# A change to a kernel

A Trainium2 kernel in Tile. Each change is traced through the code before it is run; then its result is given, and at the end why.

## The inputs

The reference program's inputs, by name, type and shape:

~~~text
x: float32 [4, 1024, 512]
ctx_1024: float32 [4, 1024, 512]
L0_xattn_Wq: float32 [512, 512]
L0_xattn_Wk: float32 [512, 512]
L0_xattn_Wv: float32 [512, 512]
L0_xattn_bv: float32 [512]
L0_xattn_Wo: float32 [512, 512]
L0_xattn_bo: float32 [512]
L0_ffn_controller: float32 [512, 32, 4]
L0_ffn_f1: float32 [512, 32, 4, 32]
L0_ffn_bias: float32 [32, 4, 32]
L0_ffn_f2: float32 [32, 4, 32, 512]
~~~

## The kernel

This version passes the check below.

~~~python
import math
from collections import deque
from contextlib import ExitStack
import concourse.bass as bass
import concourse.tile as tile
from concourse import mybir
from concourse.bass import ds, ts
from concourse.masks import make_identity
from concourse._compat import with_exitstack
F32 = mybir.dt.float32
BF16 = mybir.dt.bfloat16
AF = mybir.ActivationFunctionType
ALU = mybir.AluOpType
AX = mybir.AxisListType
PSUM = bass.MemoryType.PSUM
P = 128
EPS = 1e-5
NEG = -3.0e38
def layernorm_stats(nc, pool, x, n, eps_exp):
    stats = pool.tile([P, n, 6], F32, tag="ln_stats", name="ln_stats")
    mv = pool.tile([P, n, 2], F32, tag="ln_mv", name="ln_mv")
    rstd = pool.tile([P, n], F32, tag="ln_rstd", name="ln_rstd")
    for i in range(n):
        nc.vector.bn_stats(stats[:, i, :], x[:, i, :])
        nc.vector.bn_aggr(mv[:, i, :], stats[:, i, :])
    nc.vector.tensor_scalar_add(rstd, mv[:, :, 1], EPS)
    nc.gpsimd.tensor_tensor(rstd, rstd, eps_exp[:, :n], ALU.pow)
    return mv, rstd
@with_exitstack
def attention_phase(ctx: ExitStack, tc, consts, x, ctxT, wqT, wkT, wvT, bv, woT, bo, x2_dram):
    nc = tc.nc
    ident, ident16, mhalf = consts
    B, D, S = ctxT.shape
    HD = 32
    NC = D // P
    NT = S // P
    R = P // HD
    HS = 512
    scale = 1.0 / math.sqrt(HD)
    NU = B * NC
    wpool = ctx.enter_context(tc.tile_pool(name="attn_w", bufs=1))
    cpool = ctx.enter_context(tc.tile_pool(name="attn_ctx", bufs=3))
    kvpool = ctx.enter_context(tc.tile_pool(name="attn_kv", bufs=3))
    qpool = ctx.enter_context(tc.tile_pool(name="attn_q", bufs=2))
    ppool = ctx.enter_context(tc.tile_pool(name="attn_p", bufs=7))
    apool = ctx.enter_context(tc.tile_pool(name="attn_acc", bufs=3))
    spool = ctx.enter_context(tc.tile_pool(name="attn_small", bufs=2))
    opool = ctx.enter_context(tc.tile_pool(name="attn_out", bufs=2))
    ps_s = ctx.enter_context(tc.tile_pool(name="ps_s", bufs=3, space=PSUM))
    ps_av = ctx.enter_context(tc.tile_pool(name="ps_av", bufs=1, space=PSUM))
    ps_m = ctx.enter_context(tc.tile_pool(name="ps_m", bufs=1, space=PSUM))
    weights = {}
    def load_weight(key, src):
        w = wpool.tile([P, NC, D], F32, tag=f"w_{key}", name=f"w_{key}")
        nc.sync.dma_start(w, src.rearrange("(c p) n -> p c n", p=P))
        weights[key] = w
    cts, xnTs = {}, {}
    def load_ctx(b, half):
        ct = cpool.tile([P, NC, HS], F32, tag="ct", name=f"ct_{b}_{half}")
        nc.sync.dma_start(ct, ctxT[b, :, ts(half, HS)].rearrange("(c p) t -> p c t", p=P))
        cts[b, half] = ct
    x_t = x.rearrange("b (h t p) d -> b h p t d", p=P, t=4)
    def ln_steps(b):
        held = {}
        def begin(half):
            if half == 0:
                xnTs[b] = qpool.tile([P, NC, S], F32, tag="xnT", name=f"xnT_{b}", bufs=1)
            xt = qpool.tile([P, 4, D], F32, tag="xt", name=f"xt_{b}_{half}", bufs=1)
            nc.sync.dma_start(xt, x_t[b, half])
            held[half] = (xt, *layernorm_stats(nc, spool, xt, 4, mhalf))
        def step(t):
            half, i = divmod(t, 4)
            if i == 0:
                begin(half)
            xt, mv, rstd = held[half]
            xn = qpool.tile([P, D], F32, tag="xn", name=f"xn_{b}_{t}")
            nc.vector.tensor_scalar(
                xn, xt[:, i, :], mv[:, i, 0:1], rstd[:, i : i + 1], ALU.subtract, ALU.mult
            )
            px = ps_m.tile([P, NC, P], F32, tag="pm", name=f"px_{b}_{t}")
            for c in range(NC):
                nc.tensor.transpose(px[:, c, :], xn[:, ts(c, P)], ident)
            nc.scalar.copy(xnTs[b][:, :, ts(t, P)], px)
        return [lambda t=t: step(t) for t in range(NT)]
    ks, vs, qs = {}, {}, {}
    def kq_steps(u):
        b, hc = divmod(u, NC)
        def k_step(half):
            if half == 0:
                ks[u] = kvpool.tile([P, S], F32, tag="kT", name=f"kT_{u}")
            pk = ps_m.tile([P, HS], F32, tag="pm", name=f"pk_{u}_{half}")
            for c in range(NC):
                nc.tensor.matmul(
                    pk, lhsT=weights["k"][:, c, ts(hc, P)], rhs=cts[b, half][:, c, :],
                    start=(c == 0), stop=(c == NC - 1),
                )
                yield
            nc.scalar.copy(ks[u][:, ts(half, HS)], pk)
        def q_step(half):
            if half == 0:
                qs[u] = kvpool.tile([P, S], F32, tag="qT", name=f"qT_{u}")
            pq = ps_m.tile([P, HS], F32, tag="pm", name=f"pq_{u}_{half}")
            for c in range(NC):
                nc.tensor.matmul(
                    pq, lhsT=weights["q"][:, c, ts(hc, P)], rhs=xnTs[b][:, c, ts(half, HS)],
                    start=(c == 0), stop=(c == NC - 1),
                )
                yield
            nc.scalar.activation(qs[u][:, ts(half, HS)], pq, AF.Copy, scale=scale)
        return [q_step(0), k_step(0), q_step(1), k_step(1)]
    def v_steps(u):
        b, hc = divmod(u, NC)
        def v_step(half):
            if half == 0:
                vs[u] = kvpool.tile([P, NT, P], F32, tag="v", name=f"v_{u}", bufs=2)
            pv = ps_m.tile([P, 4, P], F32, tag="pm", name=f"pv_{u}_{half}")
            for t in range(4):
                for c in range(NC):
                    nc.tensor.matmul(
                        pv[:, t, :], lhsT=cts[b, half][:, c, ts(t, P)],
                        rhs=weights["v"][:, c, ts(hc, P)],
                        start=(c == 0), stop=(c == NC - 1),
                    )
                yield
            nc.vector.tensor_tensor(
                vs[u][:, ts(half, 4), :], pv,
                bv_sb[:, ts(hc, P)].unsqueeze(1).to_broadcast([P, 4, P]), ALU.add,
            )
        return [v_step(0), v_step(1)]
    atTs = {}
    def o_steps(b):
        def o_step(t):
            xt = opool.tile([P, D], F32, tag="xr", name=f"xr_{b}_{t}")
            nc.sync.dma_start(xt, x[b, ts(t, P), :])
            nc.gpsimd.tensor_tensor(xt, xt, bo_sb, ALU.add)
            po = ps_m.tile([P, D], F32, tag="pm", name=f"po_{b}_{t}")
            for c in range(NC):
                nc.tensor.matmul(
                    po, lhsT=atTs[b * NC + c][:, ts(t, P)], rhs=weights["o"][:, c, :],
                    start=(c == 0), stop=(c == NC - 1),
                )
                yield
            x2 = opool.tile([P, D], F32, tag="x2", name=f"x2_{b}_{t}")
            nc.vector.tensor_tensor(x2, po, xt, ALU.add)
            nc.gpsimd.dma_start(x2_dram[ds(b * S + t * P, P), :], x2)
        return [o_step(t) for t in range(NT)]
    masks = []
    for name, base in (("first", 0), ("strict", -1)):
        m = wpool.tile([P, P], BF16, tag=f"mask_{name}", name=f"mask_{name}")
        nc.gpsimd.memset(m, 0.0)
        nc.gpsimd.affine_select(
            out=m, in_=m, compare_op=ALU.is_ge, fill=NEG, base=base,
            pattern=[[-(P + 2), P]], channel_multiplier=P + 1,
        )
        masks.append(m)
    ones16 = wpool.tile([P, P], BF16, tag="ones16", name="ones16")
    nc.gpsimd.memset(ones16, 1.0)
    pick = wpool.tile([P, 4, HD], F32, tag="pick", name="pick")
    spread = wpool.tile([P, 4, P], F32, tag="spread", name="spread")
    nc.gpsimd.memset(pick, 0.0)
    for g in range(4):
        for m in range(g, HD, 4):
            nc.gpsimd.memset(pick[:, g, m : m + 1], 1.0)
        nc.vector.tensor_copy(
            spread[:, g, :].rearrange("p (r m) -> p r m", m=HD),
            ident.rearrange("p (r m) -> p r m", m=HD)[:, :, g : g + 1].to_broadcast([P, R, HD]),
        )
    mxs_tiles = []
    for n in range(2):
        m = wpool.tile([P, 4, R, HD], BF16, tag=f"mxs{n}", name=f"mxs{n}")
        nc.vector.memset(m, 0.0)
        mxs_tiles.append(m)
    nms, mxTs = {}, {}
    pieces = [(i, c0, min(HS, (i + 1) * P - c0)) for i in range(NT) for c0 in range(0, (i + 1) * P, HS)]
    def score_piece(u, k):
        i, c0, n = pieces[k]
        kT, qT = ks[u], qs[u]
        half = i // 4
        if (u, half) not in nms:
            nms[u, half] = spool.tile([P, 2, 4, R], F32, tag=f"nm{half}", name=f"nm_{u}_{half}")
        nm = nms[u, half]
        scs = [
            ps_s.tile([P, 2, HS], F32, tag="sc", name=f"sc_{u}_{k}_{g}") for g in range(2)
        ]
        diag = c0 + n == (i + 1) * P
        for r in range(R):
            rr = ds(r * HD, HD)
            nc.tensor.matmul(
                scs[r // 2][:, r % 2, :n], lhsT=qT[rr, ts(i, P)], rhs=kT[rr, ds(c0, n)],
                start=True, stop=not diag,
            )
        if diag:
            for r in range(R):
                nc.tensor.matmul(
                    scs[r // 2][:, r % 2, ds(n - P, P)], lhsT=ident16,
                    rhs=masks[0 if i == 0 else 1], start=False, stop=True,
                )
        for g in range(2):
            nc.vector.tensor_reduce(
                nm[:, c0 // HS, i % 4, ts(g, 2)], scs[g][:, :, :n], AX.X, ALU.max, negate=True
            )
    def split_maxima(u, half):
        nm = nms.pop((u, half))
        if half == 1:
            nc.vector.tensor_tensor(nm[:, 0], nm[:, 0], nm[:, 1], ALU.min)
        mxs = mxs_tiles[half]
        n = nm[:, 0]
        nc.vector.tensor_copy(mxs[:, :, :, 0], n)
        rest = spool.tile([P, 4, R], F32, tag="rest", name=f"rest_{u}_{half}")
        nc.vector.tensor_tensor(rest, n, mxs[:, :, :, 0], ALU.subtract)
        nc.vector.tensor_copy(mxs[:, :, :, 1], rest)
        nc.vector.tensor_tensor(rest, rest, mxs[:, :, :, 1], ALU.subtract)
        nc.vector.tensor_copy(mxs[:, :, :, 2], rest)
        pt = ps_m.tile([P, 4, P], BF16, tag="pm", name=f"pmx_{u}_{half}")
        for i in range(4):
            nc.tensor.transpose(pt[:, i, :], mxs[:, i].rearrange("p r m -> p (r m)"), ident16)
        mxT = spool.tile([P, HS], BF16, tag=f"mxT{half}", name=f"mxT_{u}_{half}")
        nc.vector.tensor_copy(mxT, pt.rearrange("p i q -> p (i q)"))
        mxTs[u, half] = mxT
    blocks = [(h, j) for h in range(2) for j in range(4 * (h + 1))]
    prs, accs, avs = {}, {}, {}
    def first_query(h, j):
        return max(0, j - 4 * h) * P
    def key_block(u, k):
        h, j = blocks[k]
        kT, qT, mxT = ks[u], qs[u], mxTs[u, h]
        q0 = first_query(h, j)
        n = HS - q0
        scs = [
            ps_s.tile([P, 2, HS], F32, tag="sc", name=f"st_{u}_{k}_{g}") for g in range(2)
        ]
        for r in range(R):
            rr = ds(r * HD, HD)
            nc.tensor.matmul(
                scs[r // 2][:, r % 2, :n], lhsT=kT[rr, ts(j, P)],
                rhs=qT[rr, ds(h * HS + q0, n)], start=True, stop=False,
            )
        for r in range(R):
            rr = ds(r * HD, HD)
            nc.tensor.matmul(
                scs[r // 2][:, r % 2, :n], lhsT=ones16[rr, :], rhs=mxT[rr, ds(q0, n)],
                start=False, stop=True,
            )
        prs[u, k] = []
        for g in range(2):
            pr = ppool.tile([P, 2, HS], F32, tag="pr", name=f"pr_{u}_{k}_{g}")
            nc.scalar.activation(pr[:, :, :n], scs[g][:, :, :n], AF.Exp)
            if j >= 4 * h:
                d = pr[:, :, :P]
                nc.gpsimd.affine_select(
                    out=d, in_=d, compare_op=ALU.is_ge, fill=0.0, base=0 if j == 0 else -1,
                    pattern=[[0, 2], [P + 1, P]], channel_multiplier=-(P + 2),
                )
            prs[u, k].append(pr)
        for g, engine in ((0, nc.vector), (1, nc.gpsimd)):
            pr = prs[u, k][g]
            if j == 1:
                acc = apool.tile([P, 2, HS], F32, tag="acc", name=f"acc_{u}_{h}_{g}")
                accs[u, h, g] = acc
                before = prs[u, k - 1][g]
                if q0:
                    engine.tensor_copy(acc[:, :, :q0], before[:, :, :q0])
                engine.tensor_tensor(acc[:, :, q0:], before[:, :, q0:], pr[:, :, :n], ALU.add)
            elif j > 1:
                acc = accs[u, h, g][:, :, q0:]
                engine.tensor_tensor(acc, acc, pr[:, :, :n], ALU.add)
    def weigh_values(u, k):
        h, j = blocks[k]
        q0 = first_query(h, j)
        last = 4 * (h + 1) - 1
        if j == 0:
            avs[u, h] = ps_av.tile([P, HS], F32, tag="av", name=f"av_{u}_{h}")
        pr = prs[u, k]
        for r in range(R):
            rr = ds(r * HD, HD)
            nc.tensor.matmul(
                avs[u, h][rr, q0:], lhsT=vs[u][:, j, rr], rhs=pr[r // 2][:, r % 2, : HS - q0],
                start=(j == 0), stop=(j == last),
            )
        if j == last:
            raw = opool.tile([P, HS], F32, tag="raw", name=f"raw_{u}_{h}")
            nc.scalar.copy(raw, avs.pop((u, h)))
            avs[u, h] = raw
        if k:
            prs.pop((u, k - 1), None)
    def normalize(u, h):
        pd = ps_m.tile([P, P], F32, tag="pm", name=f"pd_{u}_{h}")
        for g in range(4):
            for r in range(R):
                nc.tensor.matmul(
                    pd[ds(r * HD, HD), :], lhsT=pick[:, g, :],
                    rhs=accs[u, h, r // 2][:, r % 2, ts(g, P)],
                    start=(g == 0), stop=(g == 3),
                )
        rd = spool.tile([P, P], F32, tag="rd", name=f"rd_{u}_{h}")
        nc.vector.reciprocal(rd, pd)
        yield True
        pb = ps_m.tile([P, 4, P], F32, tag="pm", name=f"pb_{u}_{h}")
        for g in range(4):
            nc.tensor.matmul(pb[:, g, :], lhsT=spread[:, g, :], rhs=rd, start=True, stop=True)
        if h == 0:
            atTs[u] = opool.tile([P, S], F32, tag="atT", name=f"atT_{u}", bufs=5)
        nc.vector.tensor_tensor(
            atTs[u][:, ts(h, HS)], avs.pop((u, h)), pb.rearrange("p g q -> p (g q)"), ALU.mult
        )
    fill, due = deque(), deque()
    def run(steps):
        for step in steps:
            if callable(step):
                step()
            else:
                for _ in step:
                    pass
    def some(count):
        if due and next(due[0], None) is None:
            due.popleft()
        while count > 0 and fill:
            step = fill[0]
            if callable(step):
                fill.popleft()()
                count -= 1
            else:
                try:
                    next(step)
                    count -= 1
                except StopIteration:
                    fill.popleft()
    load_weight("q", wqT)
    ln0 = ln_steps(0)
    run(ln0[:1])
    load_ctx(0, 0)
    load_weight("k", wkT)
    load_ctx(0, 1)
    load_weight("v", wvT)
    bv_sb = wpool.tile([P, D], F32, tag="bv", name="bv_sb")
    nc.sync.dma_start(bv_sb, bv.partition_broadcast(P))
    bo_sb = wpool.tile([P, D], F32, tag="bo", name="bo_sb")
    nc.sync.dma_start(bo_sb, bo.partition_broadcast(P))
    load_weight("o", woT)
    run(ln0[1:])
    run(kq_steps(0))
    STEPS = len(blocks)
    LAG = 2
    pending = deque()
    for u in range(-1, NU):
        b, hc = divmod(u, NC)
        todo = []
        if u >= 0:
            if hc == 0 and b > 0:
                todo += o_steps(b - 1)
        if u + 1 < NU:
            todo += v_steps(u + 1)
        if u + 2 < NU:
            todo += kq_steps(u + 2)
        if hc == 1 and b + 1 < B and u >= 0:
            todo += ln_steps(b + 1)
            load_ctx(b + 1, 0)
        if hc == 2 and b + 1 < B and u >= 0:
            load_ctx(b + 1, 1)
        fill.extend(todo)
        weight = sum(1 if callable(t) else 4 for t in todo)
        given = 0
        for k in range(STEPS):
            if u + 1 < NU:
                score_piece(u + 1, k)
                if k == 4:
                    split_maxima(u + 1, 0)
            share = weight * (k + 1) // STEPS - given
            some(share)
            given += share
            if u >= 0:
                if k == 1 and (u, 1) not in mxTs:
                    split_maxima(u, 1)
                key_block(u, k)
            if len(pending) > LAG - 1:
                pending.popleft()()
            if u >= 0:
                def after(u=u, k=k):
                    weigh_values(u, k)
                    h, j = blocks[k]
                    if j == 4 * (h + 1) - 1:
                        due.append(normalize(u, h))
                pending.append(after)
        run(fill)
        fill.clear()
    while pending:
        pending.popleft()()
    while due:
        some(0)
    run(o_steps(B - 1))
@with_exitstack
def ffn_phase(ctx: ExitStack, tc, consts, x2_dram, ctrl, f1, biasT, f2, tie, out, y_dram):
    nc = tc.nc
    ident, _, mhalf = consts
    N, D = x2_dram.shape
    ES, F, T = 128, 32, 32
    G = N // T
    NT = N // P
    NC = D // P
    NQ = ES // 4
    GH = G // 2
    keep = ctx.enter_context(tc.tile_pool(name="ffn_keep", bufs=1))
    permT = keep.tile([ES, N], F32, tag="permT", name="permT")
    inner = keep.tile([P, NQ, G], F32, tag="inner", name="inner")
    bias_sb = keep.tile([P, NQ], F32, tag="bias", name="bias_sb")
    nc.sync.dma_start(bias_sb, biasT)
    with ExitStack() as first:
        rows = first.enter_context(tc.tile_pool(name="ffn_rows", bufs=1))
        xn = rows.tile([P, NT, D], F32, tag="xn2", name="xn2")
        perm = rows.tile([P, NT, ES], F32, tag="perm", name="perm")
        with ExitStack() as routing:
            rpool = routing.enter_context(tc.tile_pool(name="ffn_route", bufs=2))
            rw = routing.enter_context(tc.tile_pool(name="ffn_route_w", bufs=1))
            ps_x = routing.enter_context(tc.tile_pool(name="ps_x", bufs=3, space=PSUM))
            ps_l = routing.enter_context(tc.tile_pool(name="ps_l", bufs=2, space=PSUM))
            ctrl_sb = rw.tile([P, NC, ES], F32, tag="ctrl", name="ctrl_sb")
            nc.sync.dma_start(ctrl_sb, ctrl.rearrange("(c p) e -> p c e", p=P))
            tie_sb = rw.tile([P, T], F32, tag="tie", name="tie_sb")
            nc.sync.dma_start(tie_sb, tie)
            NB = 4
            for q in range(NT // NB):
                xt = rpool.tile([P, NB, D], F32, tag="xt", name=f"xt2_{q}")
                nc.sync.dma_start(
                    xt, x2_dram[ts(q, NB * P), :].rearrange("(t p) d -> p t d", p=P)
                )
                mv, rstd = layernorm_stats(nc, rpool, xt, NB, mhalf)
                xnT = rpool.tile([P, NC, NB * P], F32, tag="xnT", name=f"xnT2_{q}")
                for i in range(NB):
                    t = q * NB + i
                    nc.vector.tensor_scalar(
                        xn[:, t, :], xt[:, i, :], mv[:, i, 0:1], rstd[:, i : i + 1],
                        ALU.subtract, ALU.mult,
                    )
                    px = ps_x.tile([P, NC, P], F32, tag="px", name=f"px2_{t}")
                    for c in range(NC):
                        nc.tensor.transpose(px[:, c, :], xn[:, t, ts(c, P)], ident)
                    nc.scalar.copy(xnT[:, :, ts(i, P)], px)
                pl = ps_l.tile([ES, NB * P], F32, tag="pl", name=f"pl_{q}")
                for c in range(NC):
                    nc.tensor.matmul(
                        pl, lhsT=ctrl_sb[:, c, :], rhs=xnT[:, c, :],
                        start=(c == 0), stop=(c == NC - 1),
                    )
                ng = NB * P // T
                lg = rpool.tile([ES, ng, T], F32, tag="lg", name=f"lg_{q}")
                nc.vector.tensor_tensor(
                    lg, pl.rearrange("e (g t) -> e g t", t=T),
                    tie_sb.unsqueeze(1).to_broadcast([ES, ng, T]), ALU.add,
                )
                mx = rpool.tile([ES, ng], F32, tag="mx", name=f"mx_{q}")
                nc.vector.tensor_reduce(mx, lg, AX.X, ALU.max)
                nc.vector.tensor_tensor(
                    permT[:, ts(q, NB * P)].rearrange("e (g t) -> e g t", t=T), lg,
                    mx.unsqueeze(2).to_broadcast([ES, ng, T]), ALU.is_equal,
                )
                pp = ps_x.tile([P, NB, ES], F32, tag="px", name=f"pp_{q}")
                for i in range(NB):
                    nc.tensor.transpose(pp[:, i, :], permT[:, ts(q * NB + i, P)], ident)
                nc.scalar.copy(perm[:, ts(q, NB), :], pp)
        dpool = first.enter_context(tc.tile_pool(name="ffn_disp", bufs=2))
        f1pool = first.enter_context(tc.tile_pool(name="ffn_f1", bufs=4))
        ps_d = first.enter_context(tc.tile_pool(name="ps_d", bufs=4, space=PSUM))
        ps_i = first.enter_context(tc.tile_pool(name="ps_i", bufs=4, space=PSUM))
        TH = NT // 2
        QB = NQ // 4
        for half in range(2):
            pis = [
                ps_i.tile([P, QB, GH], F32, tag="pi", name=f"pi_{half}_{k}") for k in range(4)
            ]
            for c in range(NC):
                f1s = []
                for k in range(4):
                    f1k = f1pool.tile([P, QB * P], F32, tag="f1", name=f"f1_{half}_{c}_{k}")
                    nc.sync.dma_start(f1k, f1[ts(c, P), ts(k, QB * P)])
                    f1s.append(f1k)
                disp = dpool.tile([P, ES, GH], F32, tag="disp", name=f"disp_{half}_{c}")
                disp_v = disp.rearrange("p e (t r) -> p r t e", r=4)
                for tb in range(TH // 4):
                    pds = [
                        ps_d.tile([P, 4, ES], F32, tag="pd", name=f"pd_{half}_{c}_{tb}_{r}")
                        for r in range(4)
                    ]
                    for i in range(4):
                        t = half * TH + tb * 4 + i
                        for r in range(4):
                            nc.tensor.matmul(
                                pds[r][:, i, :],
                                lhsT=xn[ts(r, T), t, ts(c, P)],
                                rhs=perm[ts(r, T), t, :],
                                start=True, stop=True,
                            )
                    for r in range(4):
                        dst = disp_v[:, r, ts(tb, 4), :]
                        if r % 2 == 0:
                            nc.vector.tensor_copy(dst, pds[r])
                        else:
                            nc.scalar.copy(dst, pds[r])
                for k in range(4):
                    for q in range(QB):
                        for j in range(4):
                            es = (k * QB + q) * 4 + j
                            nc.tensor.matmul(
                                pis[k][ts(j, F), q, :],
                                lhsT=f1s[k][:, ds((q * 4 + j) * F, F)],
                                rhs=disp[:, es, :],
                                start=(c == 0 and q == 0), stop=(c == NC - 1),
                                skip_group_check=True,
                            )
            for k in range(4):
                for q in range(QB):
                    nq = k * QB + q
                    nc.scalar.activation(
                        inner[:, nq, ts(half, GH)], pis[k][:, q, :], AF.Relu,
                        bias=bias_sb[:, nq : nq + 1],
                    )
    with ExitStack() as second:
        f2pool = second.enter_context(tc.tile_pool(name="ffn_f2", bufs=2))
        ypool = second.enter_context(tc.tile_pool(name="ffn_y", bufs=3))
        gpool = second.enter_context(tc.tile_pool(name="ffn_g", bufs=4))
        xpool = second.enter_context(tc.tile_pool(name="ffn_x", bufs=3))
        ps_y = second.enter_context(tc.tile_pool(name="ps_y", bufs=6, space=PSUM))
        ps_o = second.enter_context(tc.tile_pool(name="ps_o", bufs=2, space=PSUM))
        for qb in range(NQ // 8):
            f2b = f2pool.tile([P, 8, D], F32, tag="f2", name=f"f2_{qb}")
            nc.sync.dma_start(f2b, f2[ts(qb, 8 * P), :].rearrange("(q p) d -> p q d", p=P))
            for qi in range(8):
                q = qb * 8 + qi
                y = ypool.tile([G, 4, D], F32, tag="y", name=f"y_{q}")
                for j in range(4):
                    py = ps_y.tile([G, D], F32, tag="py", name=f"py_{q}_{j}")
                    nc.tensor.matmul(
                        py, lhsT=inner[ts(j, F), q, :], rhs=f2b[ts(j, F), qi, :],
                        start=True, stop=True,
                    )
                    if j % 2 == 0:
                        nc.vector.tensor_copy(y[:, j, :], py)
                    else:
                        nc.scalar.copy(y[:, j, :], py)
                nc.gpsimd.dma_start(y_dram[:, ts(q, 4), :], y)
        for t in range(NT):
            yg = gpool.tile([ES, 4, D], F32, tag="yg", name=f"yg_{t}")
            nc.sync.dma_start(yg, y_dram[ts(t, 4), :, :].rearrange("g e d -> e g d"))
            xt = xpool.tile([P, D], F32, tag="xr", name=f"xr_{t}")
            nc.sync.dma_start(xt, x2_dram[ts(t, P), :])
            po = ps_o.tile([P, D], F32, tag="po", name=f"po2_{t}")
            for r in range(4):
                nc.tensor.matmul(
                    po[ts(r, T), :], lhsT=permT[:, ds(t * P + r * T, T)], rhs=yg[:, r, :],
                    start=True, stop=True,
                )
            ot = xpool.tile([P, D], F32, tag="ot", name=f"ot_{t}")
            nc.vector.tensor_tensor(ot, po, xt, ALU.add)
            nc.gpsimd.dma_start(out[ts(t, P), :], ot)
@with_exitstack
def xattn_ffn(ctx: ExitStack, tc, x, ctxT, wqT, wkT, wvT, bv, woT, bo, ctrl, f1, biasT, f2, tie, out):
    nc = tc.nc
    B, S, D = x.shape
    N = B * S
    cpool = ctx.enter_context(tc.tile_pool(name="consts", bufs=1))
    dram = ctx.enter_context(tc.tile_pool(name="scratch", bufs=1, space=bass.MemoryType.DRAM))
    ident = cpool.tile([P, P], F32, tag="ident", name="ident")
    make_identity(nc, ident)
    ident16 = cpool.tile([P, P], BF16, tag="ident16", name="ident16")
    nc.vector.tensor_copy(ident16, ident)
    mhalf = cpool.tile([P, 4], F32, tag="mhalf", name="mhalf")
    nc.gpsimd.memset(mhalf, -0.5)
    consts = (ident, ident16, mhalf)
    x2_dram = dram.tile([N, D], F32, tag="x2d", name="x2_dram")
    y_dram = dram.tile([N // 32, 128, D], F32, tag="yd", name="y_dram")
    attention_phase(tc, consts, x, ctxT, wqT, wkT, wvT, bv, woT, bo, x2_dram)
    ffn_phase(tc, consts, x2_dram, ctrl, f1, biasT, f2, tie, out, y_dram)
def kernel(**inputs):
    import numpy as np
    import concourse.bacc as bacc
    from concourse.bass_utils import run_bass_kernel_spmd
    a = {k.replace("L0_", ""): np.asarray(v) for k, v in inputs.items()}
    B, S, D = a["x"].shape
    tie = np.arange(32, dtype=np.float32) * (np.float32(1e-6) / np.float32(31))
    arrays = {
        "x": a["x"],
        "ctxT": a["ctx_1024"].transpose(0, 2, 1),
        "wqT": a["xattn_Wq"].T,
        "wkT": a["xattn_Wk"].T,
        "wvT": a["xattn_Wv"].T,
        "bv": a["xattn_bv"],
        "woT": a["xattn_Wo"].T,
        "bo": a["xattn_bo"],
        "ctrl": a["ffn_controller"].reshape(D, 128),
        "f1": a["ffn_f1"].reshape(D, 4096),
        "biasT": a["ffn_bias"].reshape(32, 128).T,
        "f2": a["ffn_f2"].reshape(4096, D),
        "tie": np.broadcast_to(tie, (128, 32)),
    }
    arrays = {f"in_{k}_dram": np.ascontiguousarray(v) for k, v in arrays.items()}
    nc = bacc.Bacc("TRN2", target_bir_lowering=False, num_devices=1)
    args = [
        nc.dram_tensor(k, v.shape, mybir.dt.from_np(v.dtype), kind="ExternalInput").ap()
        for k, v in arrays.items()
    ]
    out = nc.dram_tensor("out_dram", (B * S, D), F32, kind="ExternalOutput").ap()
    with tile.TileContext(nc) as tc:
        xattn_ffn(tc, *args, out)
    r = run_bass_kernel_spmd(nc, [arrays], core_ids=[0])
    return r.results[0]["out_dram"].reshape(B, S, D)
~~~

## The check

Each version is built for the chip and then run in the instruction-level simulator with its race detector on. The run must end, and the outputs must be finite and agree with the reference within bounds. A version can fail by a data race, a semaphore race, a deadlock, NaN or inf, wrong values, a read of memory that it has not written, or a refusal by the build. The simulator fills memory that was never written with NaN and refuses most reads of bytes that still belong to an earlier tile. Tile gives a tile its slot at its first write; tiles of one tag take their slots in the order in which the code first writes them, while other ready work may be reordered; a deadlock over slots is found when the kernel is built. The race detector takes semaphore waits and drains, with what follows from them, as order. Queue order serves between TensorE's matmuls and transposes, except in the row-tile case below; on another engine it does not order a compute instruction's write after an earlier compute instruction's read, whatever the distance. It also counts as data races, when nothing orders them, two engines on one PSUM bank and 32-partition quadrant, reads included; two matmuls from different row tiles of one tiling mode into one bank and quadrant; and two Pool instructions in which different Q7 cores both read or both write the same 16 partitions, the cores being counted from each operand's start partition. A wait on an engine's compute instruction covers its earlier compute instructions. Most reads of SBUF or PSUM bytes last written under another tensor's name are refused, padding included.

## Change 1, to the kernel above

~~~diff
--- before.py
+++ after.py
@@ -38,12 +38,17 @@
     HS = 512
     scale = 1.0 / math.sqrt(HD)
     NU = B * NC
+    LARGE, SMALL, TURN = 0.86, 0.11, 0.09
+    now, dve, act, bank = [0.0], [0.0], [0.0], [0.0]
+    def given(engine, cost):
+        engine[0] = max(engine[0], now[0] + 0.2) + cost
+        return engine[0]
     wpool = ctx.enter_context(tc.tile_pool(name="attn_w", bufs=1))
     cpool = ctx.enter_context(tc.tile_pool(name="attn_ctx", bufs=3))
     kvpool = ctx.enter_context(tc.tile_pool(name="attn_kv", bufs=3))
     qpool = ctx.enter_context(tc.tile_pool(name="attn_q", bufs=2))
-    ppool = ctx.enter_context(tc.tile_pool(name="attn_p", bufs=7))
-    apool = ctx.enter_context(tc.tile_pool(name="attn_acc", bufs=3))
+    ppool = ctx.enter_context(tc.tile_pool(name="attn_p", bufs=6))
+    apool = ctx.enter_context(tc.tile_pool(name="attn_acc", bufs=4))
     spool = ctx.enter_context(tc.tile_pool(name="attn_small", bufs=2))
     opool = ctx.enter_context(tc.tile_pool(name="attn_out", bufs=2))
     ps_s = ctx.enter_context(tc.tile_pool(name="ps_s", bufs=3, space=PSUM))
@@ -59,29 +64,39 @@
         ct = cpool.tile([P, NC, HS], F32, tag="ct", name=f"ct_{b}_{half}")
         nc.sync.dma_start(ct, ctxT[b, :, ts(half, HS)].rearrange("(c p) t -> p c t", p=P))
         cts[b, half] = ct
+    def load_step(b, half):
+        load_ctx(b, half)
+        return
+        yield
     x_t = x.rearrange("b (h t p) d -> b h p t d", p=P, t=4)
     def ln_steps(b):
-        held = {}
-        def begin(half):
+        held, ready = {}, {}
+        def load(half):
             if half == 0:
                 xnTs[b] = qpool.tile([P, NC, S], F32, tag="xnT", name=f"xnT_{b}", bufs=1)
             xt = qpool.tile([P, 4, D], F32, tag="xt", name=f"xt_{b}_{half}", bufs=1)
             nc.sync.dma_start(xt, x_t[b, half])
-            held[half] = (xt, *layernorm_stats(nc, spool, xt, 4, mhalf))
-        def step(t):
+            held[half] = xt
+        def center(t):
             half, i = divmod(t, 4)
             if i == 0:
-                begin(half)
+                held[half] = (held[half], *layernorm_stats(nc, spool, held[half], 4, mhalf))
             xt, mv, rstd = held[half]
             xn = qpool.tile([P, D], F32, tag="xn", name=f"xn_{b}_{t}")
             nc.vector.tensor_scalar(
                 xn, xt[:, i, :], mv[:, i, 0:1], rstd[:, i : i + 1], ALU.subtract, ALU.mult
             )
+            ready[t] = xn
+        def step(t):
+            if t % 4 < 3:
+                center(t + 1)
+            xn = ready.pop(t)
             px = ps_m.tile([P, NC, P], F32, tag="pm", name=f"px_{b}_{t}")
             for c in range(NC):
                 nc.tensor.transpose(px[:, c, :], xn[:, ts(c, P)], ident)
+            yield 4 * SMALL, act, 0.6
             nc.scalar.copy(xnTs[b][:, :, ts(t, P)], px)
-        return [lambda t=t: step(t) for t in range(NT)]
+        return load, center, step
     ks, vs, qs = {}, {}, {}
     def kq_steps(u):
         b, hc = divmod(u, NC)
@@ -94,7 +109,7 @@
                     pk, lhsT=weights["k"][:, c, ts(hc, P)], rhs=cts[b, half][:, c, :],
                     start=(c == 0), stop=(c == NC - 1),
                 )
-                yield
+                yield (LARGE,) if c < NC - 1 else (LARGE, act, 0.6)
             nc.scalar.copy(ks[u][:, ts(half, HS)], pk)
         def q_step(half):
             if half == 0:
@@ -105,9 +120,9 @@
                     pq, lhsT=weights["q"][:, c, ts(hc, P)], rhs=xnTs[b][:, c, ts(half, HS)],
                     start=(c == 0), stop=(c == NC - 1),
                 )
-                yield
+                yield (LARGE,) if c < NC - 1 else (LARGE, act, 0.6)
             nc.scalar.activation(qs[u][:, ts(half, HS)], pq, AF.Copy, scale=scale)
-        return [q_step(0), k_step(0), q_step(1), k_step(1)]
+        return [q_step(0), q_step(1)], [k_step(0), k_step(1)]
     def v_steps(u):
         b, hc = divmod(u, NC)
         def v_step(half):
@@ -121,29 +136,34 @@
                         rhs=weights["v"][:, c, ts(hc, P)],
                         start=(c == 0), stop=(c == NC - 1),
                     )
-                yield
+                yield (LARGE,) if t < 3 else (LARGE, dve, 0.7)
             nc.vector.tensor_tensor(
                 vs[u][:, ts(half, 4), :], pv,
                 bv_sb[:, ts(hc, P)].unsqueeze(1).to_broadcast([P, 4, P]), ALU.add,
             )
         return [v_step(0), v_step(1)]
     atTs = {}
-    def o_steps(b):
-        def o_step(t):
-            xt = opool.tile([P, D], F32, tag="xr", name=f"xr_{b}_{t}")
-            nc.sync.dma_start(xt, x[b, ts(t, P), :])
-            nc.gpsimd.tensor_tensor(xt, xt, bo_sb, ALU.add)
-            po = ps_m.tile([P, D], F32, tag="pm", name=f"po_{b}_{t}")
-            for c in range(NC):
-                nc.tensor.matmul(
-                    po, lhsT=atTs[b * NC + c][:, ts(t, P)], rhs=weights["o"][:, c, :],
-                    start=(c == 0), stop=(c == NC - 1),
-                )
-                yield
-            x2 = opool.tile([P, D], F32, tag="x2", name=f"x2_{b}_{t}")
-            nc.vector.tensor_tensor(x2, po, xt, ALU.add)
-            nc.gpsimd.dma_start(x2_dram[ds(b * S + t * P, P), :], x2)
-        return [o_step(t) for t in range(NT)]
+    residuals = {}
+    def load_residual(b, t):
+        xt = opool.tile([P, D], F32, tag="xr", name=f"xr_{b}_{t}", bufs=3)
+        nc.sync.dma_start(xt, x[b, ts(t, P), :])
+        nc.gpsimd.tensor_tensor(xt, xt, bo_sb, ALU.add)
+        residuals[b, t] = xt
+    def o_step(b, t, pool=ps_m, tag="pm", ahead=None):
+        if (b, t) not in residuals:
+            load_residual(b, t)
+        if ahead:
+            load_residual(*ahead)
+        po = pool.tile([P, D], F32, tag=tag, name=f"po_{b}_{t}")
+        for c in range(NC):
+            nc.tensor.matmul(
+                po, lhsT=atTs[b * NC + c][:, ts(t, P)], rhs=weights["o"][:, c, :],
+                start=(c == 0), stop=(c == NC - 1),
+            )
+            yield (LARGE,) if c < NC - 1 else (LARGE, dve, 0.7)
+        xt = residuals.pop((b, t))
+        nc.vector.tensor_tensor(xt, po, xt, ALU.add)
+        nc.gpsimd.dma_start(x2_dram[ds(b * S + t * P, P), :], xt)
     masks = []
     for name, base in (("first", 0), ("strict", -1)):
         m = wpool.tile([P, P], BF16, tag=f"mask_{name}", name=f"mask_{name}")
@@ -195,6 +215,8 @@
                     scs[r // 2][:, r % 2, ds(n - P, P)], lhsT=ident16,
                     rhs=masks[0 if i == 0 else 1], start=False, stop=True,
                 )
+        now[0] += LARGE * n / HS + TURN + (0.3 if diag else 0.0)
+        given(dve, 2 * (0.15 + 2.1e-3 * n))
         for g in range(2):
             nc.vector.tensor_reduce(
                 nm[:, c0 // HS, i % 4, ts(g, 2)], scs[g][:, :, :n], AX.X, ALU.max, negate=True
@@ -211,10 +233,13 @@
         nc.vector.tensor_copy(mxs[:, :, :, 1], rest)
         nc.vector.tensor_tensor(rest, rest, mxs[:, :, :, 1], ALU.subtract)
         nc.vector.tensor_copy(mxs[:, :, :, 2], rest)
+        given(dve, 1.0)
+        yield None
         pt = ps_m.tile([P, 4, P], BF16, tag="pm", name=f"pmx_{u}_{half}")
         for i in range(4):
             nc.tensor.transpose(pt[:, i, :], mxs[:, i].rearrange("p r m -> p (r m)"), ident16)
-        mxT = spool.tile([P, HS], BF16, tag=f"mxT{half}", name=f"mxT_{u}_{half}")
+        yield 0.3, dve, 0.4
+        mxT = spool.tile([P, HS], BF16, tag=f"mxT{half}", name=f"mxT_{u}_{half}", bufs=1 + half)
         nc.vector.tensor_copy(mxT, pt.rearrange("p i q -> p (i q)"))
         mxTs[u, half] = mxT
     blocks = [(h, j) for h in range(2) for j in range(4 * (h + 1))]
@@ -241,6 +266,8 @@
                 scs[r // 2][:, r % 2, :n], lhsT=ones16[rr, :], rhs=mxT[rr, ds(q0, n)],
                 start=False, stop=True,
             )
+        now[0] += (LARGE * 1.25) * n / HS + TURN
+        given(act, 2 * (0.2 + 1.8e-3 * n))
         prs[u, k] = []
         for g in range(2):
             pr = ppool.tile([P, 2, HS], F32, tag="pr", name=f"pr_{u}_{k}_{g}")
@@ -252,18 +279,23 @@
                     pattern=[[0, 2], [P + 1, P]], channel_multiplier=-(P + 2),
                 )
             prs[u, k].append(pr)
-        for g, engine in ((0, nc.vector), (1, nc.gpsimd)):
-            pr = prs[u, k][g]
-            if j == 1:
-                acc = apool.tile([P, 2, HS], F32, tag="acc", name=f"acc_{u}_{h}_{g}")
-                accs[u, h, g] = acc
-                before = prs[u, k - 1][g]
-                if q0:
-                    engine.tensor_copy(acc[:, :, :q0], before[:, :, :q0])
-                engine.tensor_tensor(acc[:, :, q0:], before[:, :, q0:], pr[:, :, :n], ALU.add)
-            elif j > 1:
-                acc = accs[u, h, g][:, :, q0:]
-                engine.tensor_tensor(acc, acc, pr[:, :, :n], ALU.add)
+    def add_sums(u, k, g, engine):
+        h, j = blocks[k]
+        q0 = first_query(h, j)
+        n = HS - q0
+        pr = prs[u, k][g]
+        if j == 1:
+            acc = apool.tile([P, 2, HS], F32, tag="acc", name=f"acc_{u}_{h}_{g}")
+            accs[u, h, g] = acc
+            before = prs[u, k - 1][g]
+            if q0:
+                engine.tensor_copy(acc[:, :, :q0], before[:, :, :q0])
+            engine.tensor_tensor(acc[:, :, q0:], before[:, :, q0:], pr[:, :, :n], ALU.add)
+        elif j > 1:
+            acc = accs[u, h, g][:, :, q0:]
+            engine.tensor_tensor(acc, acc, pr[:, :, :n], ALU.add)
+        if engine is nc.vector and j:
+            given(dve, 0.1 + 2.2e-3 * n)
     def weigh_values(u, k):
         h, j = blocks[k]
         q0 = first_query(h, j)
@@ -277,8 +309,10 @@
                 avs[u, h][rr, q0:], lhsT=vs[u][:, j, rr], rhs=pr[r // 2][:, r % 2, : HS - q0],
                 start=(j == 0), stop=(j == last),
             )
+        now[0] += LARGE * (HS - q0) / HS + TURN
         if j == last:
-            raw = opool.tile([P, HS], F32, tag="raw", name=f"raw_{u}_{h}")
+            given(act, 0.6)
+            raw = opool.tile([P, HS], F32, tag="raw", name=f"raw_{u}_{h}", bufs=1)
             nc.scalar.copy(raw, avs.pop((u, h)))
             avs[u, h] = raw
         if k:
@@ -292,44 +326,74 @@
                     rhs=accs[u, h, r // 2][:, r % 2, ts(g, P)],
                     start=(g == 0), stop=(g == 3),
                 )
+        yield 0.9, dve, 1.0
         rd = spool.tile([P, P], F32, tag="rd", name=f"rd_{u}_{h}")
         nc.vector.reciprocal(rd, pd)
-        yield True
+        yield None
         pb = ps_m.tile([P, 4, P], F32, tag="pm", name=f"pb_{u}_{h}")
         for g in range(4):
             nc.tensor.matmul(pb[:, g, :], lhsT=spread[:, g, :], rhs=rd, start=True, stop=True)
+        yield 4 * 2 * SMALL, dve, 0.7
         if h == 0:
-            atTs[u] = opool.tile([P, S], F32, tag="atT", name=f"atT_{u}", bufs=5)
+            atTs[u] = opool.tile([P, S], F32, tag="atT", name=f"atT_{u}", bufs=7)
         nc.vector.tensor_tensor(
             atTs[u][:, ts(h, HS)], avs.pop((u, h)), pb.rearrange("p g q -> p (g q)"), ALU.mult
         )
-    fill, due = deque(), deque()
-    def run(steps):
-        for step in steps:
-            if callable(step):
-                step()
-            else:
-                for _ in step:
-                    pass
-    def some(count):
-        if due and next(due[0], None) is None:
-            due.popleft()
-        while count > 0 and fill:
-            step = fill[0]
-            if callable(step):
-                fill.popleft()()
-                count -= 1
-            else:
-                try:
-                    next(step)
-                    count -= 1
-                except StopIteration:
-                    fill.popleft()
+    fill, soon = deque(), deque()
+    open_step, owed = [None], [0.0]
+    def run(step):
+        for part in step:
+            if part:
+                now[0] += part[0]
+    def advance(step):
+        part = next(step, None)
+        if part is None:
+            return False
+        now[0] += part[0]
+        owed[0] -= part[0]
+        if len(part) == 1:
+            return True
+        bank[0] = given(part[1], part[2])
+        more = next(step, "end")
+        if more is None:
+            soon.append((now[0] + 1.5, step))
+        return False
+    def choose(force):
+        for i in range(len(soon)):
+            if soon[i][0] <= now[0] or (force and not fill):
+                step = soon[i][1]
+                del soon[i]
+                return step
+        return fill.popleft() if fill else None
+    def slot(credit):
+        owed[0] += credit
+        while owed[0] > 0:
+            if open_step[0] is None:
+                if now[0] < bank[0]:
+                    return
+                open_step[0] = choose(False)
+                if open_step[0] is None:
+                    return
+            if not advance(open_step[0]):
+                open_step[0] = None
+    def one_part():
+        if open_step[0] is None:
+            open_step[0] = choose(True)
+        if not advance(open_step[0]):
+            open_step[0] = None
+    def begin(step, wait):
+        next(step)
+        soon.append((now[0] + wait, step))
     load_weight("q", wqT)
-    ln0 = ln_steps(0)
-    run(ln0[:1])
+    ln_load, ln_center, ln_step = ln_steps(0)
+    ln_load(0)
+    ln_center(0)
     load_ctx(0, 0)
     load_weight("k", wkT)
+    for t in range(4):
+        run(ln_step(t))
+    ln_load(1)
+    ln_center(4)
     load_ctx(0, 1)
     load_weight("v", wvT)
     bv_sb = wpool.tile([P, D], F32, tag="bv", name="bv_sb")
@@ -337,57 +401,85 @@
     bo_sb = wpool.tile([P, D], F32, tag="bo", name="bo_sb")
     nc.sync.dma_start(bo_sb, bo.partition_broadcast(P))
     load_weight("o", woT)
-    run(ln0[1:])
-    run(kq_steps(0))
+    for t in range(4, NT):
+        run(ln_step(t))
+    for steps in kq_steps(0):
+        for step in steps:
+            run(step)
+    def o_todo(b, t0, t1):
+        return [o_step(b, t, ahead=(b, t + 1) if t + 1 < NT else None) for t in range(t0, t1)]
     STEPS = len(blocks)
     LAG = 2
-    pending = deque()
+    pending, sums = deque(), deque()
+    next_ln = None
     for u in range(-1, NU):
         b, hc = divmod(u, NC)
-        todo = []
-        if u >= 0:
-            if hc == 0 and b > 0:
-                todo += o_steps(b - 1)
-        if u + 1 < NU:
-            todo += v_steps(u + 1)
-        if u + 2 < NU:
-            todo += kq_steps(u + 2)
-        if hc == 1 and b + 1 < B and u >= 0:
-            todo += ln_steps(b + 1)
+        q_todo, k_todo = kq_steps(u + 2) if u + 2 < NU else ([], [])
+        v_todo = v_steps(u + 1) if u + 1 < NU else []
+        more = 0 <= b < B - 1
+        rows = []
+        if b > 0:
+            if hc == 0:
+                load_residual(b - 1, 0)
+            ends = (4, 6, 8, 8) if more else (2, 4, 8, 8)
+            rows = o_todo(b - 1, ends[hc - 1] if hc else 0, ends[hc])
+        norm = []
+        if more and hc == 1:
+            next_ln = ln_steps(b + 1)
+            next_ln[0](0)
+            next_ln[1](0)
+            norm = [next_ln[2](t) for t in range(4)]
             load_ctx(b + 1, 0)
-        if hc == 2 and b + 1 < B and u >= 0:
-            load_ctx(b + 1, 1)
-        fill.extend(todo)
-        weight = sum(1 if callable(t) else 4 for t in todo)
-        given = 0
+        elif more and hc == 2:
+            next_ln[0](1)
+            next_ln[1](4)
+            norm = [next_ln[2](t) for t in range(4, NT)]
+        if more and hc == 2:
+            fill.extend(q_todo[:1] + norm + v_todo + [load_step(b + 1, 1)])
+            fill.extend(q_todo[1:] + k_todo + rows)
+        else:
+            fill.extend(q_todo + v_todo + k_todo + norm + rows)
+        total = 4 * LARGE * (len(fill) - len(norm)) + 4 * SMALL * len(norm) + 4.0
+        owed[0] = 0.0
         for k in range(STEPS):
             if u + 1 < NU:
                 score_piece(u + 1, k)
                 if k == 4:
-                    split_maxima(u + 1, 0)
-            share = weight * (k + 1) // STEPS - given
-            some(share)
-            given += share
+                    begin(split_maxima(u + 1, 0), 3.0)
+                if k == STEPS - 1:
+                    begin(split_maxima(u + 1, 1), 3.0)
+            slot(total / (2 * STEPS))
             if u >= 0:
-                if k == 1 and (u, 1) not in mxTs:
-                    split_maxima(u, 1)
+                h, j = blocks[k]
+                while (u, h) not in mxTs:
+                    one_part()
                 key_block(u, k)
-            if len(pending) > LAG - 1:
+            if sums:
+                sums.popleft()()
+            if len(pending) == LAG or (pending and u < 0):
                 pending.popleft()()
             if u >= 0:
-                def after(u=u, k=k):
+                def add(u=u, k=k):
+                    add_sums(u, k, 0, nc.vector)
+                def weigh(u=u, k=k):
                     weigh_values(u, k)
                     h, j = blocks[k]
                     if j == 4 * (h + 1) - 1:
-                        due.append(normalize(u, h))
-                pending.append(after)
-        run(fill)
-        fill.clear()
+                        soon.append((now[0], normalize(u, h)))
+                add_sums(u, k, 1, nc.gpsimd)
+                sums.append(add)
+                pending.append(weigh)
+            slot(total / (2 * STEPS))
+        while fill or open_step[0]:
+            one_part()
+    while sums:
+        sums.popleft()()
     while pending:
         pending.popleft()()
-    while due:
-        some(0)
-    run(o_steps(B - 1))
+    while soon or open_step[0]:
+        one_part()
+    for t in range(NT):
+        run(o_step(B - 1, t, ps_s, "sc", (B - 1, t + 1) if t + 1 < NT else None))
 @with_exitstack
 def ffn_phase(ctx: ExitStack, tc, consts, x2_dram, ctrl, f1, biasT, f2, tie, out, y_dram):
     nc = tc.nc
@@ -567,7 +659,8 @@
     consts = (ident, ident16, mhalf)
     x2_dram = dram.tile([N, D], F32, tag="x2d", name="x2_dram")
     y_dram = dram.tile([N // 32, 128, D], F32, tag="yd", name="y_dram")
-    attention_phase(tc, consts, x, ctxT, wqT, wkT, wvT, bv, woT, bo, x2_dram)
+    with tc.manual_schedule(engines={mybir.EngineType.PE}):
+        attention_phase(tc, consts, x, ctxT, wqT, wkT, wvT, bv, woT, bo, x2_dram)
     ffn_phase(tc, consts, x2_dram, ctrl, f1, biasT, f2, tie, out, y_dram)
 def kernel(**inputs):
     import numpy as np
~~~

### Trace

1. The hunks, in order.
 - Clock floats and `given(engine, cost)`. Python only, no device bytes.
 - `attn_p` goes from 7 to 6 slots and `attn_acc` from 3 to 4.
 - `load_step`, and LN split into `load`, `center`, `step`. Tags `xt`, `xn`, `xnT`, `pm`.
 - Q/K/V steps now yield cost tuples; `kq_steps` returns two lists.
 - `o_step` reads a residual loaded ahead (`xr`, 3 slots) and sums in place; tag `x2` is gone.
 - `split_maxima` is a generator; `mxT0` has 1 slot, `mxT1` 2.
 - `add_sums` is separate; the vector half runs one trip late.
 - `raw` drops to 1 slot, `atT` rises to 7, `normalize` has three parts.
 - `some` is replaced by `slot`, `one_part`, `choose`; the driver is rewritten.
 - The last projections use `ps_s`, tag `sc`.
 - `manual_schedule(engines={PE})` wraps the phase. Its body is not printed; it is taken as fixing TensorE to code order.

2. Sizes. `po` is [P,D] F32 in one 2 KiB bank, and `ends` has four entries indexed by `hc`, so D=512 and NC=4. S=1024 gives NT=8, 12 blocks and 12 pieces. PSUM: `sc` 3×2 banks, `av` 1, `pm` 1, total 8. The final `po` in `sc` fits a two-bank slot.

3. SBUF bytes per partition.
 - Weights pool: 32768+4096+512+256+512+2048+2048 = 42240. Constants: 512+256+32 = 800.
 - `ct` 24576; kT, qT, v 32768; xnT, xt, xn 28672; `pr` 24576; `acc` 16384.
 - Small pool: LN 320, nm 512, rest 128, mxT 1024+2048, rd 1024 = 5056.
 - Out pool: xr 6144, raw 2048, atT 28672 = 36864.
 - The sum is 211936. The Trainium skill gives about 208 KiB usable. It fits by about 900 bytes.

4. Does one `pm` slot suffice? After the prologue, where `run` exhausts each step, a step opens `pm` only while it is `open_step`, and `advance` calls `next` again after a three-tuple, so the evacuation is traced before another step is chosen. `begin(split_maxima...)` stops at `yield None`, before `pt` exists. `normalize` stops after the reciprocal, with `pd` already read. No two `pm` tiles interleave.

5. `pr`, 6 slots, two per block. At trip k, `key_block(k)` reuses the slots of k-3. Their readers are `weigh(k-3)`, popped at trip k-1 (LAG 2), and `add_sums(k-3)`. When block k-2 has j=1, `add_sums(k-2,0)` reads them too, and it runs at trip k-1. All are traced earlier, so nothing waits on later PE work. `weigh(k-2)` pops key k-3, which no later `before` needs.

6. Are sums complete before `pd`? `add_sums(u,3,0)` runs at k=4 and the h=0 normalize is queued at k=5. `add_sums(u,11,0)` runs at k=0 of the next unit and its normalize is queued at k=1. Both are written under the `acc` name first.

7. `acc`, 4 slots, two per half. (u,1) at k=5 needs the two of (u-1,1), whose `pd` matmuls are queued at k=1. If `pd` were issued behind `score_piece(u+1, 8)`, whose second `sc` tile waits for the Exps of block 7, which need the `pr` of block 4, PE would wait on itself. So the pace matters.
 Credit per slot is `total/24`. With six fill steps (hc=3) it is (20.64+4)/24 = 1.03. At k=1 the second slot normally finds `open_step` closed or within 3.44 of closing, and `choose` scans `soon` first. That puts `pd` by about k=3.

8. `raw`, 1 slot, is tighter. raw(u,0) is written in `weigh(u,3)` at k=5 and needs raw(u-1,1) released by the second normalize part. `weigh(u,4)` at k=6 needs the `av` slot that this copy frees, so `pb` must stand before it on PE.
 Worst case: a step left open 3.44, `pd` 0.9, another fill step 3.44 during the 1.5 wait, then `pb`. `pb` may start once about 8 is spent, with 0.9 of debt, so some 9 slots at 1.03. From k=1's second slot, slot 9 is k=5's second and slot 10 precedes `weigh(4)`. It holds, narrowly.
 A likely run is faster: q0 spends 3.44 by k=1's first slot, `pd` goes at k=1's second, and `pb` at k=2's second.

9. Can `now[0] < bank[0]` stall slots? Modelled DVE per unit is about 23 for scores, 9 for sums and 9 for the rest, 41. PE is about 55 to 62. DVE does not run away, and unpaid credit stays in `owed`.

10. Last unit, fill empty: `rows` is 8..8, total 4.0, credit 0.167. Split takes 0.3 at k=0. Normalize(NU-2,1) arrives at k=1 and pays 0.9 in the second slot, leaving -0.53. Four slots later, k=3's second, `pb` runs, before k=5. Normalize(NU-1,0), queued at k=5, starts near k=6 and ends near k=8, before raw(NU-1,1) in the flush. `choose(True)` with empty fill takes `soon[0]`, so the final loop never gets None.

11. Middle trip for raw(u,1), written at k=1 of u+1: it needs `pb` of (u,0), queued at k=5 of u. Seven trips plus the fill drain cover that.

12. Maxima. Half 0's rows end at piece 3, and the split begins at k=4; `mxT0` is last read by `key_block(u,3)`, traced before it, so one slot serves. `mxT1` may be made while `key_block(u,11)` still reads the old one; it has two. `while (u, h) not in mxTs` advances time or reaches the queued split, so it ends.

13. LN and context. `center(t+1)` needs the xn of t-1, already transposed: two slots hold. In hc=1, `q_todo` comes before `norm`, so xnT(b) is read out before its slot is rewritten. In hc=2, q half 0 needs only rows 0–3, done in hc=1, and q half 1 follows `norm`. `load_step(b+1,1)` follows `v_todo`, the last reader of ct(b,0), and precedes k half 1.

14. `v`, 2 slots: v(u+1) needs `weigh(u-1,11)`, at k=1. Three slots before it give at most about 4.6 of credit, against 3.44 for q0 (and 3.44 for q1 too, except in hc=2) plus a full v step of 3.44 (in hc=2, the transposes as well). No v evacuation precedes it, so `pm` is not trapped.

15. Output rows. hc=0 projects at most t=0..3, needing only half 0 of the last atT; half 1 is produced during that unit, before t≥4 in later units. Live atT: four old and three new through hc=2, seven; the eighth comes after all rows. `xr` is written by DMA before the Pool add, then overwritten in place by VectorE and stored. The operands are one PSUM and one SBUF input, legal by the Trainium skill.

16. Forecast. The riskiest access is the single-slot `raw` against `weigh(u,4)`; the line that closes it is `soon.append((now[0], normalize(u, h)))` with `choose` scanning `soon` first, and the margin is about one slot in the worst alignment. Space closes by about 900 bytes. No race or unwritten read was found; if it fails, a slot deadlock at build is the first candidate. A pass is expected.

Verdict before the run: it passes the check (chance of passing: 75 in 100).

### Result

The version passed the check. It also gave the right result on a Trainium2 chip.

## Why change 1 passed

A near version deadlocked:

~~~text
DeadlockException: Deadlock detected!
Tile xr_3_0_9369 (needed by I-9370, InstDMACopy from kernel.py::149) is waiting for a slot of tag 'xr' of pool 'attn_out' (bufs=3); all of that tag's slots are held by xr_2_5_8903, xr_2_6_9218, xr_2_7_9250.
Tile atT_15_9196 (needed by I-9197, InstTensorTensor from kernel.py::339) is waiting for a slot of tag 'atT' of pool 'attn_out' (bufs=7); all of that tag's slots are held by atT_10_6631, atT_11_7164, atT_12_7720, atT_13_8257, atT_14_8835, atT_8_5389, atT_9_5996.
Tile po_2_5_9221 (needed by I-9222, InstMatmult from kernel.py::159) is waiting for a slot of tag 'pm' of pool 'ps_m' (bufs=1); all of that tag's slots are held by pb_15_0_9191.
[cut]
~~~

From that version to this one:

~~~diff
--- before.py
+++ after.py
@@ -422,5 +422,5 @@
             if hc == 0:
                 load_residual(b - 1, 0)
-            ends = (4, 6, 8, 8) if more else (2, 3, 5, 8)
+            ends = (4, 6, 8, 8) if more else (2, 4, 8, 8)
             rows = o_todo(b - 1, ends[hc - 1] if hc else 0, ends[hc])
         norm = []
@@ -436,5 +436,6 @@
             norm = [next_ln[2](t) for t in range(4, NT)]
         if more and hc == 2:
-            fill.extend(v_todo + [load_step(b + 1, 1)] + norm + q_todo + k_todo + rows)
+            fill.extend(q_todo[:1] + norm + v_todo + [load_step(b + 1, 1)])
+            fill.extend(q_todo[1:] + k_todo + rows)
         else:
             fill.extend(q_todo + v_todo + k_todo + norm + rows)
~~~

The kernel could most easily have broken at the seven `atT` slots. Batch 3 writes `atT_12` to `atT_14` while batch 2's output rows still read `atT_8` to `atT_11`. The line that keeps it right is `ends = (4, 6, 8, 8) if more else (2, 4, 8, 8)`. For the last batch all eight rows of batch 2 are queued by `hc` 2, and `while fill or open_step[0]` drains them before unit 15. So `atT_15`, the eighth tile of the two batches, finds batch 2's tiles released.

With `(2, 3, 5, 8)` rows 5, 6 and 7 were left to unit 15. `normalize(u, h)` for unit 15, half 0, came out of `soon` ahead of them. Its `pb_15_0` took the only `pm` slot, and its evacuation writes `atT_15`. The message shows the cycle: `atT_15` waits while `atT_8` to `atT_14` hold all seven slots, and `po_2_5`, whose row reads the old four, waits for `pm` held by `pb_15_0`. The wait of `xr_3_0` follows from rows 5 to 7 never finishing.

The deciding rule, that a tile waits until its tag has a free slot, is in the message; the slot counts and order are in the code.

The trace in hindsight. Step 15 decided it: "four old and three new through hc=2, seven; the eighth comes after all rows" closes the real risk.

Step 14 is false in part. "at most about 4.6" is 4.8 for ten fill steps (38.4/24 × 3). "against 3.44 for q0" fails for u=14, where `q_todo` is empty: three slots give 3.08, the fourth v part starts at 2.58, so an evacuation can precede `weigh_values(13, 11)`, contrary to "No v evacuation precedes it". It likely only waits, since that weighing needs nothing from it.

Step 9's "about 55 to 62" is about 69 with four output rows and 23 in the last unit.

Step 16 put the greatest risk at `raw`; the near version broke at `atT`. Steps 7 to 10 rest on estimated pacing; the pass settles the doubts about `raw`, `acc` and the spare bytes.

To carry over. When deferred work is spread over later units, count the live tiles of its inputs in the unit that writes the next one. Check whether the step waiting for that slot already holds a single PSUM slot which the deferred work needs.
